# A change to a kernel

A Trainium2 kernel in raw Bass for eight cores. Each change is traced through the code before it is run; then its result is given, and at the end why.

## The inputs

From the reference program:

~~~python
kernel_name = 'mk_prb_d1_jaxref_2048_b23f8f'
def setup_inputs(seed: int = 0):
    np.random.seed(seed)
    _w = jnp.asarray
    def _L0_attn_setup():
        import jax, jax.numpy as jnp
        import numpy as np
        B, T, HID = (2, 2048, 2048)
        H, KV, D = (32, 8, 64)
        G = H // KV
        WINDOW = 256
        THETA = 10000.0
        def _rotate_half(u):
            u1, u2 = (u[..., :D // 2], u[..., D // 2:])
            return jnp.concatenate([-u2, u1], axis=-1)
        key = jax.random.key(seed)
        ks = jax.random.split(key, 10)
        s_in = 1.0 / np.sqrt(HID)
        s_o = 1.0 / np.sqrt(H * D)
        return {'x': jax.random.normal(ks[0], (B, T, HID), jnp.float32), 'Wq': jax.random.normal(ks[1], (HID, H * D), jnp.float32) * s_in, 'bq': jax.random.normal(ks[2], (H * D,), jnp.float32) * 0.01, 'Wk': jax.random.normal(ks[3], (HID, KV * D), jnp.float32) * s_in, 'bk': jax.random.normal(ks[4], (KV * D,), jnp.float32) * 0.01, 'Wv': jax.random.normal(ks[5], (HID, KV * D), jnp.float32) * s_in, 'bv': jax.random.normal(ks[6], (KV * D,), jnp.float32) * 0.01, 'Wo': jax.random.normal(ks[7], (H * D, HID), jnp.float32) * s_o, 'bo': jax.random.normal(ks[8], (HID,), jnp.float32) * 0.01, 'sinks': jax.random.normal(ks[9], (H,), jnp.float32) * 0.1}
    _L0_attn_in = _L0_attn_setup()
    def _L0_ffn_setup():
        import jax, jax.numpy as jnp
        import numpy as np
        EPS = 1e-05
        def _quant_weight(w):
            scale = jnp.mean(jnp.abs(w)) + EPS
            wq = jnp.clip(jnp.round(w / scale), -1.0, 1.0)
            return (wq, scale)
        def _quant_act(x):
            s = jnp.max(jnp.abs(x), axis=-1, keepdims=True) / 127.0 + EPS
            xq = jnp.clip(jnp.round(x / s), -128.0, 127.0)
            return (xq, s)
        def _qlinear(x, w):
            wq, ws = _quant_weight(w)
            xq, xs = _quant_act(x)
            y = jnp.einsum('bsi,oi->bso', xq, wq)
            return y * xs * ws
        key = jax.random.key(seed)
        k1, k2, k3, k4 = jax.random.split(key, 4)
        H, I = (2048, 8192)
        x = jax.random.normal(k1, (4, 4096, H), dtype=jnp.float32)
        w_gate = jax.random.normal(k2, (I, H), dtype=jnp.float32) * (1.0 / np.sqrt(H))
        w_up = jax.random.normal(k3, (I, H), dtype=jnp.float32) * (1.0 / np.sqrt(H))
        w_down = jax.random.normal(k4, (H, I), dtype=jnp.float32) * (1.0 / np.sqrt(I))
        return {'x': x, 'w_gate': w_gate, 'w_up': w_up, 'w_down': w_down}
    _L0_ffn_in = _L0_ffn_setup()
    _d = {
        "L0_attn_x": _L0_attn_in["x"],
        "L0_attn_Wq": _L0_attn_in["Wq"],
        "L0_attn_bq": _L0_attn_in["bq"],
        "L0_attn_Wk": _L0_attn_in["Wk"],
        "L0_attn_bk": _L0_attn_in["bk"],
        "L0_attn_Wv": _L0_attn_in["Wv"],
        "L0_attn_bv": _L0_attn_in["bv"],
        "L0_attn_Wo": _L0_attn_in["Wo"],
        "L0_attn_bo": _L0_attn_in["bo"],
        "L0_attn_sinks": _L0_attn_in["sinks"],
        "L0_ffn_w_gate": _L0_ffn_in["w_gate"],
        "L0_ffn_w_up": _L0_ffn_in["w_up"],
        "L0_ffn_w_down": _L0_ffn_in["w_down"],
    }
    _x0 = _d["L0_attn_x"]
    _d["L0_attn_x"] = jax.random.normal(jax.random.fold_in(jax.random.key(seed), 1), (8, 2048, 2048), dtype=_x0.dtype)
    del _x0
    return _d
~~~

## The kernel

This version passes the check below. Parts that the changes do not touch are left out, as marked.

~~~python
import numpy as np
import ml_dtypes
import concourse.bass as bass
import concourse.mybir as mybir
from concourse.bass_utils import run_bass_kernel_spmd
from contextlib import ExitStack
F32 = mybir.dt.float32
BF16 = mybir.dt.bfloat16
F8 = mybir.dt.float8e4
AX = mybir.AxisListType.X
AF = mybir.ActivationFunctionType
OP = mybir.AluOpType
# ... lines 13 to 41 left out
def build_nc(T):
# ... lines 43 to 49 left out
        return nc.dram_tensor(name, shape, dt, kind="ExternalInput").ap()
    def scrd(name, shape, dt):
        return nc.dram_tensor(name, shape, dt, kind="Internal").ap()
# ... lines 53 to 59 left out
    c.wg_d = din("wg_r", [32, 128, 4096]); c.wu_d = din("wu_r", [32, 128, 4096])
# ... lines 61 to 74 left out
    def gsb(name, shape, dt):
        return c.ges.enter_context(nc.sbuf_tensor(name, shape, dt))
    c.sem = lambda name: c.ges.enter_context(nc.semaphore(name))
    class DQ:
        def __init__(self, name, nslots):
            self.sems = [c.sem(f"{name}{i}") for i in range(nslots)]
            self.tot = [0] * nslots
        def inc(self, inst, slot=0):
            inst.then_inc(self.sems[slot], 16)
            self.tot[slot] += 16
            return (slot, self.tot[slot])
        def wait(self, eng, mark):
# ... lines 87 to 93 stand in the diff
    c.on1_t = gsb("on1_t", [1, 128], F32)
    c.bq_t = gsb("bq_t", [128, HDCN], F32)
    c.bk_t = gsb("bk_t", [128, 4], F32)
    c.dum = gsb("dum", [128, 8], F32)
    c.eps_t = gsb("eps_t", [128, 1], F32)
# ... lines 99 to 106 left out
def _attn(c):
    nc, blk, T, TCN = c.nc, c.blk, c.T, c.TCN
    cur = [(nc.sbuf_base + 31) // 32 * 32]
    def at(name, shape, dt, nbytes, off=None):
        if off is None:
            off = cur[0]
            cur[0] += (nbytes + 31) // 32 * 32
        return nc.alloc_sbuf_tensor_at(name, shape, dt, offset=off)
# ... lines 115 to 127 left out
    wst = [at(f"wst{i}", [128, 1024], F32, 4096) for i in range(2)]
    wH = [at(f"wH{i}", [128, 2048], BF16, 4096) for i in range(2)]
    wL = [at(f"wL{i}", [128, 2048], BF16, 4096) for i in range(2)]
# ... lines 131 to 152 left out
    oH = [at(f"oH{i}", [128, 512], BF16, 1024) for i in range(2)]
    oL = [at(f"oL{i}", [128, 512], BF16, 1024) for i in range(2)]
    kcH = at("kcH", [128, 1024], BF16, 2048)
# ... lines 156 to 162 stand in the diff
    es1.close()
    es = ExitStack()
    psm = lambda n, s, d=F32: es.enter_context(nc.psum_tensor(n, s, d))
    pS = [psm("pS0", [128, 1024]), psm("pS1", [128, 1024])]
    pP = psm("pP", [128, 1024])
# ... lines 168 to 174 stand in the diff
    t_lq = c.sem("t_lq"); s_lh = c.sem("s_lh"); s_lq = c.sem("s_lq")
    s_ll = c.sem("s_ll"); v_ll = c.sem("v_ll"); v_own = c.sem("v_own"); v_cst = c.sem("v_cst")
    s_wh = c.sem("s_wh"); v_wl = c.sem("v_wl")
# ... lines 178 to 184 left out
    v_z1 = c.sem("v_z1"); s_z1 = c.sem("s_z1")
    mk = {}
    NU = 256
    NG = 261
    G_PRE = (128, 129, 130)
    def unit_of(G):
        if 0 <= G < 128:
            return G
        if 131 <= G < 259:
            return G - 3
        return None
# ... lines 196 to 202 left out
        U = unit_of(G)
# ... lines 204 to 214 left out
    for h in range(2):
        for b in range(16):
            g = b // 4
            q = [(h, "Q", b + 1, 0), (h, "Q", b + 1, 1)]
            if b == 15:
                fill = ([(1, "K", 0, 0), (1, "K", 0, 1), (1, "Q", 0, 0)]
                        if h == 0 else [])
            elif g == 3:
                fill = q
            elif b % 4 == 0:
                fill = q + [(h, "K", g + 1, 0)]
            elif b % 4 == 1:
                fill = [q[0], (h, "K", g + 1, 1), q[1]]
            elif b % 4 == 2:
                fill = q + [(h, "V", g + 1, 0)]
            else:
                fill = [q[0], (h, "V", g + 1, 1), q[1]]
            if h == 0 and b == 0:
                fill = fill[2:]
# ... lines 234 to 245 left out
    end_g = {}
    for h in range(2):
        for b in range(16):
            n = len(bj[h, b])
            for i, j in enumerate(bj[h, b]):
                end_g[j] = g_of(h * 128 + b * 8) + (8 * (i + 1) + n - 1) // n - 1
    for i, j in enumerate(pre1):
        end_g[j] = G_PRE[i]
    jend = {}
    for j, G in end_g.items():
        jend.setdefault(G, []).append(j)
    wblk, wlast = [], {}
    for j, (h, kind, i, ch) in enumerate(jobs):
        if (h, kind, i) not in wlast:
            wblk.append((h, kind, i))
        wlast[h, kind, i] = j
    widx = {w: n for n, w in enumerate(wblk)}
# ... lines 263 to 269 stand in the diff
    def unit(U):
        h, r = U // 128, U % 128
# ... lines 272 to 277 stand in the diff
            if t >= 3:
                eng.wait_ge(v_xn, t - 2)
            mk["x", t] = qX.inc(eng.dma_start(
                out=xb[t % 3][:], in_=c.x_d[t * 128:(t + 1) * 128, :]), t % 3)
        for t in range(2):
            load_x(t)
        for dst, src in [(c.idb_t, c.idb_d), (c.idf_t, c.idf_d), (c.RT_t, c.RT_d),
# ... lines 285 to 292 stand in the diff
                mk["w", i] = qW.inc(eng.dma_start(
                    out=wst[i % 2][:],
                    in_=c.wqkv_d[w_src(n), :, hf * 1024:(hf + 1) * 1024]), i % 2)
        def load_trig(h, ch):
            qT.inc(eng.dma_start(out=cosT[:, ch * 512:(ch + 1) * 512],
                                 in_=c.cos_d[:, (2 * h + ch) * 512:
                                             (2 * h + ch + 1) * 512]), ch)
            mk["trig", h, ch] = qT.inc(eng.dma_start(
                out=sinT[:, ch * 512:(ch + 1) * 512],
                in_=c.sin_d[:, (2 * h + ch) * 512:(2 * h + ch + 1) * 512]), ch)
# ... lines 303 to 322 left out
        for ch in range(2):
            load_trig(0, ch)
        for t in range(TCN + 1):
# ... lines 326 to 333 left out
            if t in (2, 5, 10, 12, 14):
                load_w({2: 1, 5: 2, 10: 3, 12: 4, 14: 5}[t])
        for s in range(2):
# ... lines 337 to 356 stand in the diff
                    eng.wait_ge(t_job, j + 1)
                    for x, d in ((xnh, c.xnh_d), (xnl, c.xnl_d)):
                        mk["xr", ch] = qXr.inc(eng.dma_start(
                            out=x[:, ch * 8192:(ch + 1) * 8192], in_=d[ch]), ch)
            for j in jend.get(G - 3, []):
                h, kind, i, ch = jobs[j]
                if h == 0 and kind == "Q" and i == 15:
                    eng.wait_ge(v_r, j + 1)
                    load_trig(1, ch)
            U = unit_of(G - 2)
            if U is not None and U % 4 == 3:
# ... lines 368 to 371 left out
                for d, o in ((c.oh_d, oH), (c.ol_d, oL)):
                    mk["o", U // 4] = qO.inc(eng.dma_start(
# ... lines 374 to 386 stand in the diff
        def done(ins):
            nown[0] += 1
            ins.then_inc(v_own, 1)
# ... lines 390 to 395 stand in the diff
        def bn(t):
            st = lst[t % 4]
            qX.wait(eng, mk["x", t])
# ... lines 399 to 404 left out
        def ln(t):
# ... lines 406 to 411 left out
            eng.tensor_scalar(out=xn[t % 2][:], in0=xb[t % 3][:], scalar1=mv[:, 0:1],
                              scalar2=mv[:, 3:4], op0=OP.subtract,
                              op1=OP.mult).then_inc(v_xn, 1)
            eng.wait_ge(v_xn, t + 1)
            done(eng.tensor_reduce(out=mv[:, 4:5], in_=xn[t % 2][:], axis=AX, op=OP.max,
                                   apply_absolute_value=True))
# ... lines 418 to 423 left out
        def ln_q(t):
# ... lines 425 to 427 left out
            eng.tensor_scalar(out=xn[t % 2][:], in0=xn[t % 2][:],
                              scalar1=lmv[t % 4][:, 5:6], scalar2=C23, op0=OP.mult,
                              op1=OP.add).then_inc(v_xq, 1)
        def ln_out(t):
            s, tl = t // 4, t % 4
            if t >= 9:
                qNs.wait(eng, mk["ns", t - 1, 1])
# ... lines 435 to 437 left out
                    "p (e x) -> p e x", e=16)[:, 0:8, tl * 128:(tl + 1) * 128]
            else:
# ... lines 440 to 454 stand in the diff
                eng.wait_ge(t_job, j + 1)
                if j >= 2:
# ... lines 457 to 459 left out
                eng.tensor_tensor(out=rb[j % 2][:].rearrange("p (t x) -> p t x", t=4),
                                  in0=pf[j % 2][:].rearrange("p (t x) -> p t x", t=4),
                                  in1=bsl, op=OP.add).then_inc(v_r, 1)
# ... lines 463 to 467 left out
            qT.wait(eng, mk["trig", h, ch])
            if j >= 1:
                eng.wait_ge(v_r, j)
            eng.tensor_tensor(out=rt2[:], in0=pf[j % 2][:],
                              in1=sinT[:, ch * 512:(ch + 1) * 512],
                              op=OP.mult).then_inc(v_jf, 1)
            eng.wait_ge(v_jf, j + 1)
            eng.wait_ge(p_cos, k + 1)
            eng.tensor_tensor(out=rb[j % 2][:], in0=rb[j % 2][:], in1=rt2[:],
                              op=OP.add).then_inc(v_r, 1)
        def job_out(j):
            h, kind, i, ch = jobs[j]
            if kind == "Q":
                hi, lo = qH[i % 2], qL[i % 2]
            elif kind == "K":
                hi, lo = kH[i % 2], kL[i % 2]
            else:
                hi, lo = vH[i % 2], vL[i % 2]
            sl = slice(ch * 512, (ch + 1) * 512)
            eng.wait_ge(s_hi, j + 1)
            eng.tensor_tensor(out=lo[:, sl], in0=rb[j % 2][:], in1=hi[:, sl],
                              op=OP.subtract).then_inc(v_fin, 1)
        bn(0)
        bn(1)
        for t in range(TCN + 1):
            if t < TCN:
                ln(t)
# ... lines 495 to 501 stand in the diff
                job_out(t - 9)
            if t in (6, 8):
# ... lines 504 to 510 left out
        def p_lo(U):
# ... lines 512 to 514 left out
            eng.tensor_tensor(
# ... lines 516 to 518 left out
                op=OP.subtract).then_inc(v_pl, 1)
# ... lines 520 to 533 left out
        def recips(U):
            for hd in range(2):
                eng.wait_ge(s_ex, 2 * U + hd + 1)
                eng.reciprocal(out=smt[U % 2][:, 4 + hd:5 + hd],
                               in_=smt[U % 2][:, 2 + hd:3 + hd]).then_inc(v_rc, 1)
        def o_lo(U):
            k = (U // 4) % 2
            sl = slice((U % 4) * 128, (U % 4 + 1) * 128)
            eng.wait_ge(s_oh, U + 1)
            eng.tensor_tensor(out=oL[k][:, sl],
                              in0=pP[:, 0:128],
                              in1=oH[k][:, sl], op=OP.subtract).then_inc(v_ol, 1)
        for G in range(-1, NG):
            pu, ns = prev_u(G), next_s(G)
            if pu is not None:
# ... lines 549 to 572 stand in the diff
    @blk.scalar
    def _(eng):
        eng.wait_ge(v_cst, 1)
        def std(t):
            eng.wait_ge(v_bn, t + 1)
            eng.activation(out=lmv[t % 4][:, 2:3], in_=lmv[t % 4][:, 1:2], func=AF.Sqrt,
                           bias=c.eps_t[:], scale=1.0).then_inc(s_std, 1)
        def x_hi(t):
# ... lines 581 to 584 left out
            eng.activation(out=xhb[t % 2][:], in_=xn[t % 2][:], func=AF.Copy, bias=0.0,
                           scale=1.0).then_inc(s_xh, 1)
        def x_q(t):
# ... lines 588 to 590 left out
            eng.activation(out=xqb[:], in_=xn[t % 2][:], func=AF.Copy, bias=-C23,
                           scale=1.0).then_inc(s_xq, 1)
        def half_of(ap, e0):
            return ap.rearrange("p (e x) -> p e x", e=16)[:, e0:e0 + 8, :]
        def ln_hi(t):
            s, tl = t // 4, t % 4
            for i in range(2):
# ... lines 598 to 601 left out
                else:
                    if i == 0 and t >= 9:
                        qNs.wait(eng, mk["ns", t - 1, 0])
                    dst = half_of(sth[:], 8 * i)
                eng.activation(out=dst, in_=pln[i][:].rearrange("p (e x) -> p e x", e=8),
                               func=AF.Copy, bias=0.0, scale=1.0).then_inc(s_lh, 1)
        def ln_lo(t):
# ... lines 609 to 613 left out
            else:
                if t >= 9:
                    qNs.wait(eng, mk["ns", t - 1, 1])
                dst = half_of(stl[:], 8)
            eng.activation(out=dst, in_=pln[3][:].rearrange("p (e x) -> p e x", e=8),
                           func=AF.Copy, bias=0.0, scale=1.0).then_inc(s_ll, 1)
        def ln_xq(t):
            for i in range(2):
                eng.wait_ge(t_lq, 2 * t + i + 1)
                if i == 0 and t >= 2:
                    qXs.wait(eng, mk["xs", t - 2])
# ... lines 625 to 640 stand in the diff
                return
            k = qk_idx[j]
            bias = c.bq_t[:, i:i + 1] if kind == "Q" else c.bk_t[:, i:i + 1]
            eng.wait_ge(t_job, j + 1)
            if j >= 2 and j - 2 in qk_idx:
                eng.wait_ge(t_rt, qk_idx[j - 2] + 1)
                eng.wait_ge(p_cos, qk_idx[j - 2] + 1)
            eng.activation(out=qs[j % 2][:], in_=pf[j % 2][:], func=AF.Identity,
                           bias=bias, scale=1.0).then_inc(s_qs, 1)
        def job_hi(j):
            h, kind, i, ch = jobs[j]
            sl = slice(ch * 512, (ch + 1) * 512)
# ... lines 653 to 658 left out
            else:
                hi = (kH if kind == "K" else vH)[i % 2]
                if h == 0 and i == 1:
                    for r in range(2):
                        qNs.wait(eng, mk["ns", TCN - 1, r])
                n = 128 * h + 32 * (i - 1)
                if n > 0:
                    eng.wait_ge(t_s if kind == "K" else t_av, n)
                if h == 1 or i >= 2:
                    eng.wait_ge(p_car, min(i - 1, 4) if h == 0 else 4)
            eng.activation(out=hi[:, sl], in_=rb[j % 2][:], func=AF.Copy, bias=0.0,
                           scale=1.0).then_inc(s_hi, 1)
        std(0)
        std(1)
        for t in range(TCN + 1):
# ... lines 674 to 679 left out
                std(t + 2)
            if t < TCN:
                ln_hi(t)
# ... lines 683 to 689 stand in the diff
                job_hi(t - 8)
            if t in (5, 6):
                q_in(t - 5)
            if t >= 9 and t - 7 < NPRE:
                q_in(t - 7)
        def p_hi(U):
# ... lines 696 to 700 left out
            eng.activation(
                out=ptH[U % 2][:].rearrange("p (h x) -> p h x", h=2)[:, :, c0:384],
                in_=pP[:].rearrange("p (h x) -> p h x", h=2)[:, :, c0:384],
                func=AF.Copy, bias=0.0, scale=1.0).then_inc(s_ph, 1)
        def exps(U):
# ... lines 706 to 710 left out
            for hd in range(2):
                eng.activation(out=pb[U % 2][:, hd * 392 + c0:hd * 392 + 385],
                               in_=pS[U % 2][:, hd * 512 + c0:hd * 512 + 385],
                               func=AF.Exp, bias=smt[U % 2][:, hd:hd + 1], scale=1.0,
                               accum_out=smt[U % 2][:, 2 + hd:3 + hd]).then_inc(s_ex, 1)
        def o_hi(U):
            k = (U // 4) % 2
            eng.wait_ge(t_av, U + 1)
            if U >= 8 and U % 4 == 0:
                qO.wait(eng, mk["o", U // 4 - 2])
            eng.activation(out=oH[k][:, (U % 4) * 128:(U % 4 + 1) * 128],
                           in_=pP[:, 0:128],
                           func=AF.Copy, bias=0.0, scale=1.0).then_inc(s_oh, 1)
        for G in range(-1, NG):
# ... lines 725 to 749 stand in the diff
    def _(eng):
        def x_lo(t):
# ... lines 752 to 754 left out
            eng.tensor_tensor(out=xlb[t % 2][:], in0=xn[t % 2][:], in1=xhb[t % 2][:],
                              op=OP.subtract).then_inc(p_xl, 1)
        def cos_part(j):
            if j not in qk_idx:
                return
            h, kind, i, ch = jobs[j]
            eng.wait_ge(s_qs, qk_idx[j] + 1)
            if j >= 2:
                eng.wait_ge(s_hi, j - 1)
                eng.wait_ge(v_fin, j - 1)
            qT.wait(eng, mk["trig", h, ch])
            eng.tensor_tensor(out=rb[j % 2][:], in0=qs[j % 2][:],
                              in1=cosT[:, ch * 512:(ch + 1) * 512],
                              op=OP.mult).then_inc(p_cos, 1)
        def carry(j):
            h, kind, i, ch = jobs[j]
# ... lines 771 to 782 left out
        for t in range(TCN + 1):
            if t < TCN:
                x_lo(t)
            if t in (5, 6):
                cos_part(t - 5)
            if t >= 9 and t - 7 < NPRE:
                cos_part(t - 7)
        def norm(U):
            h, b, tl, t, nk = unit(U)
            c0 = (3 - nk) * 128
            for hd in range(2):
                sl = slice(hd * 392 + c0, hd * 392 + 384)
                eng.wait_ge(v_rc, 2 * U + hd + 1)
                eng.tensor_scalar(out=pb[U % 2][:, sl], in0=pb[U % 2][:, sl],
                                  scalar1=smt[U % 2][:, 4 + hd:5 + hd], scalar2=None,
# ... lines 798 to 807 stand in the diff
                for j in range(NPRE):
                    carry(j)
            for j in jend.get(G - 3, []):
# ... lines 811 to 813 left out
    def _(eng):
        qC.wait(eng, mk["consts"])
        def ln_tr(t, i, src, sem):
# ... lines 817 to 839 left out
        pend = []
        def rope(force=False):
            while pend and (force or pend[0][1] <= 0):
                j = pend.pop(0)[0]
                eng.wait_ge(s_qs, qk_idx[j] + 1)
                eng.matmul(pf[j % 2][:], c.RT_t[:], qs[j % 2][:], start=True,
                           stop=True).then_inc(t_rt, 1)
        def job_begin(j):
# ... lines 848 to 855 stand in the diff
                eng.wait_ge(s_lh, 8 * (ch + 1))
                eng.wait_ge(s_ll, 4 * (ch + 1))
                eng.wait_ge(v_ll, 4 * (ch + 1))
            if h == 1 and kind == "K":
                qXr.wait(eng, mk["xr", ch])
        def job_mm(j, k):
            h, kind, i, ch = jobs[j]
            wi = widx[h, kind, i] % 2
            if kind == "V":
                tl, r = k // 48, k % 48
                kt, ps = r // 3, r % 3
                w = (wL if ps == 1 else wH)[wi][:, kt * 128:(kt + 1) * 128]
                o = ch * 8192 + kt * 512 + tl * 128
                x = (xnl if ps == 2 else xnh)[:, o:o + 128]
# ... lines 870 to 881 stand in the diff
                tot = 192 // per
                if state[1] == 0:
                    job_begin(j)
                n = min(ticks // per, tot - state[1])
                for k in range(state[1], state[1] + n):
                    ins = job_mm(j, k)
                ticks -= n * per
                state[1] += n
# ... lines 890 to 902 stand in the diff
        for t in range(5):
            ln_t(t)
# ... lines 905 to 909 left out
        rope(True)
# ... lines 911 to 972 left out
        def avs(U):
            h, b, tl, t, nk = unit(U)
            g = b // 4
            eng.wait_ge(v_fin, jpos[h, "V", g, tl // 4] + 1)
            eng.wait_ge(v_pl, U + 1)
            for kc in range(3 - nk, 3):
                for ps in range(3):
                    for hd in range(2):
                        sl = tl - 2 + kc
# ... lines 982 to 995 left out
        for G in range(0, NG):
            pu, ns, U = prev_u(G), next_s(G), unit_of(G)
            if G in G_PRE:
                if pu is not None:
                    avs(pu)
                whole(pre1[G - G_PRE[0]])
                if ns is not None:
                    rope(True)
                    scores(ns)
                continue
            if ns is not None:
                scores(ns)
            n, stop_at = 0, 0
            if U is not None:
# ... lines 1010 to 1022 stand in the diff
    es.close()
def _wo(c):
    nc, blk, T, TCN = c.nc, c.blk, c.T, c.TCN
    es = ExitStack()
    sb = lambda n, s, d: es.enter_context(nc.sbuf_tensor(n, s, d))
# ... lines 1028 to 1036 left out
    stg = [sb(f"stg{i}", [128, 2048], F32) for i in range(2)]
# ... lines 1038 to 1042 left out
    s_d = c.sem("s_d"); v_d = c.sem("v_d")
    mk = {}
# ... lines 1045 to 1082 left out
    def _(eng):
        eng.wait_ge(c.phz, PB)
        eng.wait_ge(v_wo, 16)
        for n in range(64):
            if n >= 2 and n % 2 == 0:
                eng.wait_ge(s_d, n // 2)
# ... lines 1089 to 1095 left out
    def _(eng):
        eng.wait_ge(c.phz, PB)
        q_b.wait(eng, mk["bo"])
# ... lines 1099 to 1102 left out
        for t in range(TCN):
            pp = p15[t % 2]
            q_o.wait(eng, mk["o", t])
# ... lines 1106 to 1125 left out
    def _(eng):
        eng.wait_ge(c.phz, PB)
        eng.wait_ge(t_bo, 1)
        eng.tensor_copy(out=bo_b[:], in_=p15[1][:]).then_inc(v_bo, 1)
        for i in range(16):
            eng.wait_ge(s_wo, i + 1)
            sl = slice(i * 2048, (i + 1) * 2048)
            eng.tensor_tensor(out=wol_s[:, sl], in0=stg[i % 2][:], in1=woh_s[:, sl],
                              op=OP.subtract).then_inc(v_wo, 1)
# ... lines 1135 to 1141 stand in the diff
            if t >= 2:
                q_y.wait(eng, mk["y", t - 2])
            eng.tensor_tensor(out=ty[t % 2][:], in0=p15[t % 2][:], in1=bo_b[:],
                              op=OP.add).then_inc(v_y0, 1)
            q_x.wait(eng, mk["x", t])
            eng.wait_ge(v_y0, t + 1)
            eng.tensor_tensor(out=ty[t % 2][:], in0=ty[t % 2][:], in1=xb15[:],
                              op=OP.add).then_inc(v_ty, 1)
        q_y.wait(eng, mk["y", TCN - 2])
        q_y.wait(eng, mk["y", TCN - 1])
        eng.memset(c.dum[:, 1:2], 0.0).then_inc(c.phz, 1)
    @blk.scalar
    def _(eng):
        eng.wait_ge(c.phz, PB)
        for i in range(16):
            q_w.wait(eng, mk["w", i])
            eng.activation(out=woh_s[:, i * 2048:(i + 1) * 2048], in_=stg[i % 2][:],
                           func=AF.Copy, bias=0.0, scale=1.0).then_inc(s_wo, 1)
        for n in range(0, 64, 2):
# ... lines 1161 to 1167 stand in the diff
def _ffn(c):
    nc, blk, T, TCN, SCN = c.nc, c.blk, c.T, c.TCN, c.SCN
    es = ExitStack()
# ... lines 1171 to 1177 left out
    def at(name, shape, dt, nbytes, off=None):
        if off is None:
            off = cur[0]
            cur[0] += (nbytes + 31) // 32 * 32
        return nc.alloc_sbuf_tensor_at(name, shape, dt, offset=off)
# ... lines 1183 to 1225 left out
    mk = {}
# ... lines 1227 to 1282 left out
    def _(eng):
        eng.wait_ge(c.phz, PB)
        def load(tile):
# ... lines 1286 to 1292 left out
            if tile[0] == "w":
                _, g, j = tile
                src = (c.wg_d, c.wu_d)[j % 2][g, :, (j // 2) * 1024:(j // 2 + 1) * 1024]
            elif tile[0] == "d":
                cb, kt = tile[1] // 32, 2 * (tile[1] % 32)
                src = c.wd_d[cb, :, kt * 512:(kt + 2) * 512]
            else:
                _, t, p = tile
                if t % 4 == 0 and p == 0:
                    for i in range(4):
                        q_zs.wait(eng, mk[("z", UL + t + i)])
                src = c.zt_d[t, :, p * 1024:(p + 1) * 1024]
# ... lines 1305 to 1329 left out
        for k in range(NK):
# ... lines 1331 to 1333 left out
            else:
                q_zs.wait(eng, mk[("z", NU - 4 + k)])
# ... lines 1336 to 1352 left out
        q_yo.wait(eng, mk[("o", NK - 2)])
        q_yo.wait(eng, mk[("o", NK - 1)])
    @blk.vector
    def _(eng):
# ... lines 1357 to 1366 left out
        done(eng.tensor_reduce(out=smf[:, 0:3],
                               in_=c.wsum[:].rearrange("p (m x) -> p m x", m=3),
                               axis=AX, op=OP.add))
        self_wait()
        eng.tensor_copy(out=smf[:, 12:13], in_=smf[:, 0:1]).then_inc(v_sc, 1)
        eng.wait_ge(t_sc, 1)
        done(eng.tensor_scalar(out=smf[:, 3:6], in0=pT[:, 0:3],
                               scalar1=float(2.0 ** -24), scalar2=1e-5,
                               op0=OP.mult, op1=OP.add))
        self_wait()
        done(eng.reciprocal(out=smf[:, 6:9], in_=smf[:, 3:6]))
        done(eng.tensor_scalar(out=xsu[:], in0=c.xs_all[:], scalar1=smf[:, 4:5],
                               scalar2=None, op0=OP.mult))
        self_wait()
        done(eng.reciprocal(out=epsz[:], in_=xsu[:]))
        done(eng.tensor_scalar(out=xssw[:], in0=xsu[:], scalar1=smf[:, 5:6],
                               scalar2=None, op0=OP.mult))
        self_wait()
        done(eng.tensor_scalar(out=epsz[:], in0=epsz[:], scalar1=1e-5, scalar2=None,
                               op0=OP.mult))
        self_wait()
        eng.tensor_copy(out=smf[:, 13:14], in_=epsz[:, 0:1]).then_inc(v_sc, 1)
        def quant(tile):
            n = pos[tile]
            col = 8 if tile[0] == "d" else 6 + tile[2] % 2
            q_it.wait(eng, mk[tile])
            eng.tensor_scalar(out=ring[n % 4][:], in0=ring[n % 4][:],
                              scalar1=smf[:, col:col + 1], scalar2=C23,
                              op0=OP.mult, op1=OP.add).then_inc(v_ts, 1)
        def zquant(tile):
            n = pos[tile]
            _, t, p = tile
            q_it.wait(eng, mk[tile])
            sl = mB[:, t * 128:(t + 1) * 128].unsqueeze(1).broadcast_to([128, 8, 128])
            r3 = ring[n % 4][:].rearrange("p (k x) -> p k x", k=8)
            eng.tensor_tensor(out=r3, in0=r3, in1=sl, op=OP.mult).then_inc(v_zt, 1)
# ... lines 1403 to 1409 left out
            eng.tensor_scalar(out=zqT[t % 2][:, p * 1024:(p + 1) * 1024],
                              in0=ring[n % 4][:], scalar1=C23, scalar2=C23,
                              op0=OP.add, op1=OP.subtract).then_inc(v_zq, 1)
# ... lines 1413 to 1430 left out
        def gate(u):
            g, s, b = unit(u)
            eng.wait_ge(t_u, u + 1)
            if u >= 4:
                eng.wait_ge(v_m, u - 3)
                q_zs.wait(eng, mk[("z", u - 4)])
            eng.tensor_tensor(out=za[u % 4][:], in0=pu6[2 * (u % 3)][:],
                              in1=xsB[:, s * 512:(s + 1) * 512],
                              op=OP.mult).then_inc(v_g, 1)
        def zmul(u):
            eng.wait_ge(s_si, u + 1)
            eng.tensor_tensor(out=za[u % 4][:], in0=za[u % 4][:],
                              in1=pu6[2 * (u % 3) + 1][:],
                              op=OP.mult).then_inc(v_z, 1)
# ... lines 1445 to 1452 left out
        def row_scale(s):
            cs = slice(4 * s, 4 * s + 4)
            eng.wait_ge(t_rm, s + 1)
            done(eng.tensor_reduce(out=smf[:, 9:13],
                                   in_=pT[:].rearrange("p (j x) -> p j x", j=4),
                                   axis=AX, op=OP.max))
# ... lines 1459 to 1494 left out
        def yout(k):
            t, cb = grp(k)
            eng.wait_ge(t_k, k + 1)
            q_yl.wait(eng, mk[("y", k)])
# ... lines 1499 to 1518 left out
    def _(eng):
        eng.wait_ge(c.phz, PB)
        eng.wait_ge(v_sc, 2)
        def sign(tile):
# ... lines 1523 to 1538 left out
            eng.activation(out=dst, in_=ring[n % 4][:], func=AF.Sign, bias=nC23[:],
                           scale=1.0, saturate=False).then_inc(s_sg, 1)
        def zabs(u):
            eng.wait_ge(v_z, u + 1)
            eng.activation(out=pu6[2 * (u % 3)][:], in_=za[u % 4][:], func=AF.Abs,
                           bias=0.0, scale=1.0).then_inc(s_ab, 1)
        for j in range(8):
            sign(("w", 0, j))
        for u in range(NU):
# ... lines 1548 to 1551 left out
            eng.activation(out=za[u % 4][:], in_=za[u % 4][:], func=AF.Silu, bias=0.0,
                           scale=smf[:, 3:4]).then_inc(s_si, 1)
# ... lines 1554 to 1701 left out
~~~

## The check

Each version is built for the chip and then run in the instruction-level simulator with its race detector on. The run must end, and the outputs must be finite and agree with the reference within bounds. A version can fail by a data race, a semaphore race, a deadlock, NaN or inf, wrong values, a read of memory that it has not written, or a refusal by the build. The simulator fills memory that was never written with NaN and refuses most reads of bytes that still belong to an earlier tile.

## Change 1, to the kernel above

~~~diff
--- before.py
+++ after.py
@@ -87,7 +87,7 @@
             eng.wait_ge(self.sems[mark[0]], mark[1])
     c.DQ = DQ
     c.xs_all = gsb("xs_all", [128, c.TCN], F32)
-    c.wsum = gsb("wsum", [128, 192], F32)
+    c.wsum = gsb("wsum", [128, 384], F32)
     c.idb_t = gsb("idb_t", [128, 128], BF16)
     c.idf_t = gsb("idf_t", [128, 128], F32)
     c.RT_t = gsb("RT_t", [128, 128], F32)
@@ -156,7 +156,7 @@
     kcL = at("kcL", [128, 1024], BF16, 2048)
     vcH = at("vcH", [128, 1024], BF16, 2048)
     vcL = at("vcL", [128, 1024], BF16, 2048)
-    wsb = [at(f"wsb{i}", [128, 2048], F32, 8192) for i in range(2)]
+    wsb = [at(f"wsb{i}", [128, 1024], F32, 4096) for i in range(4)]
     es1 = ExitStack()
     pln = [es1.enter_context(nc.psum_tensor(f"pln{i}", [128, 1024], BF16))
            for i in range(6)]
@@ -168,7 +168,7 @@
     pf = [psm("pfq0", [128, 512]), psm("pfq1", [128, 512])]
     qC = c.DQ("qC", 1); qX = c.DQ("qX", 3); qW = c.DQ("qW", 2)
     qXs = c.DQ("qXs", 2); qNs = c.DQ("qNs", 2); qXr = c.DQ("qXr", 2)
-    qT = c.DQ("qT", 2); qO = c.DQ("qOs", 2); qZ = c.DQ("qZ", 2)
+    qT = c.DQ("qT", 2); qO = c.DQ("qOs", 2); qZ = c.DQ("qZ", 4)
     v_bn = c.sem("v_bn"); s_std = c.sem("s_std"); v_xn = c.sem("v_xn")
     s_xh = c.sem("s_xh"); p_xl = c.sem("p_xl"); v_xq = c.sem("v_xq")
     s_xq = c.sem("s_xq"); t_lh = c.sem("t_lh"); t_ll = c.sem("t_ll")
@@ -263,7 +263,10 @@
     NW = len(wblk)
     wsplit = {}
     for n in range(6, NW):
-        wsplit.setdefault(end_g[wlast[wblk[n - 2]]] + 1, []).append(n)
+        G0 = end_g[wlast[wblk[n - 2]]]
+        dense = any(g in G_PRE for g in range(G0 - 1, G0 + 5))
+        for hf in range(2):
+            wsplit.setdefault(G0 + (1 if dense else 2 + hf), []).append((n, hf))
     def w_src(n):
         h, kind, i = wblk[n]
         return i if kind == "Q" else (16 + i if kind == "K" else 20 + i)
@@ -272,6 +275,11 @@
         b, tl = r // 8, r % 8
         t = 8 * h + tl
         return h, b, tl, t, min(t, 2) + 1
+    NZ = 256
+    Z_AT = (1, 2, 2, 4, 5, 5, 7, 7)
+    zunit = {}
+    for n in range(NZ):
+        zunit.setdefault(n // 8 * 8 + Z_AT[n % 8], []).append(n)
     @blk.sync
     def _(eng):
         def load_x(t):
@@ -285,8 +293,8 @@
                          (c.on1_t, c.on1_d), (c.bq_t, c.bq_d), (c.bk_t, c.bk_d),
                          (snk, c.sinks_d), (bvB, c.bv_d), (mask2, c.mask_d)]:
             mk["consts"] = qC.inc(eng.dma_start(out=dst[:], in_=src), 0)
-        def load_w(n):
-            for hf in range(2):
+        def load_w(n, halves=(0, 1)):
+            for hf in halves:
                 i = 2 * n + hf
                 if i >= 2:
                     eng.wait_ge(v_wl, i - 1)
@@ -337,20 +345,16 @@
             qXs.wait(eng, mk["xs", TCN - 2 + s])
             qNs.wait(eng, mk["ns", TCN - 1, s])
         def load_z(n):
-            if n >= 2:
-                m = n - 2
-                if m % 2 == 0:
-                    eng.wait_ge(s_z1, m // 2 + 1)
-                else:
-                    eng.wait_ge(v_z1, m // 2 + 1)
-            src = (c.wg_d, c.wu_d)[n // 64][(n % 64) // 2, :,
-                                            (n % 2) * 2048:(n % 2 + 1) * 2048]
-            mk["z", n] = qZ.inc(eng.dma_start(out=wsb[n % 2][:], in_=src), n % 2)
+            if n >= 4:
+                eng.wait_ge((s_z1, v_z1)[n % 2], (n - 4) // 2 + 1)
+            src = (c.wg_d, c.wu_d)[n // 128][(n % 128) // 4, :,
+                                             (n % 4) * 1024:(n % 4 + 1) * 1024]
+            mk["z", n] = qZ.inc(eng.dma_start(out=wsb[n % 4][:], in_=src), n % 4)
         load_w(6)
         for G in range(0, NG):
-            for n in wsplit.get(G - 1, []):
+            for n, hf in wsplit.get(G - 1, []):
                 if n + 1 < NW:
-                    load_w(n + 1)
+                    load_w(n + 1, (hf,))
             for j in jend.get(G - 1, []):
                 h, kind, i, ch = jobs[j]
                 if h == 0 and kind == "Q" and i == 15:
@@ -374,13 +378,14 @@
                         out=d.transpose([1, 0, 2])[:, t - 3:t + 1,
                                                    b * 128:(b + 1) * 128],
                         in_=o[k][:].rearrange("p (t x) -> p t x", t=4)), k)
+            if G == 0:
+                for n in range(3):
+                    load_z(n)
             U = unit_of(G)
-            if U is not None and U >= 128:
-                if U == 128:
-                    load_z(0)
-                    load_z(1)
-                elif U - 128 + 1 < 128:
-                    load_z(U - 128 + 1)
+            if U is not None:
+                for n in zunit.get(U, []):
+                    if n + 3 < NZ:
+                        load_z(n + 3)
     @blk.vector
     def _(eng):
         nown = [0]
@@ -390,6 +395,7 @@
         def own():
             eng.wait_ge(v_own, nown[0])
         eng.memset(c.eps_t[:], 1e-5)
+        eng.memset(c.wsum[:, 320:384], 0.0)
         qC.wait(eng, mk["consts"])
         eng.tensor_scalar(out=c.bq_t[:], in0=c.bq_t[:], scalar1=0.125, scalar2=None,
                           op0=OP.mult).then_inc(v_cst, 1)
@@ -440,15 +446,14 @@
                 dst = stl[:].rearrange("p (e x) -> p e x", e=16)[:, 0:8, :]
             eng.tensor_copy(out=dst, in_=pln[2][:].rearrange(
                 "p (e x) -> p e x", e=8)).then_inc(v_ll, 1)
-        def w_lo(n):
-            for hf in range(2):
-                i = 2 * n + hf
-                sc = 0.125 if wblk[n][1] == "Q" else 1.0
-                sl = slice(hf * 1024, (hf + 1) * 1024)
-                eng.wait_ge(s_wh, i + 1)
-                eng.scalar_tensor_tensor(out=wL[n % 2][:, sl], in0=wst[i % 2][:],
-                                         scalar=sc, in1=wH[n % 2][:, sl], op0=OP.mult,
-                                         op1=OP.subtract, reverse1=False).then_inc(v_wl, 1)
+        def w_lo(n, hf):
+            i = 2 * n + hf
+            sc = 0.125 if wblk[n][1] == "Q" else 1.0
+            sl = slice(hf * 1024, (hf + 1) * 1024)
+            eng.wait_ge(s_wh, i + 1)
+            eng.scalar_tensor_tensor(out=wL[n % 2][:, sl], in0=wst[i % 2][:],
+                                     scalar=sc, in1=wH[n % 2][:, sl], op0=OP.mult,
+                                     op1=OP.subtract, reverse1=False).then_inc(v_wl, 1)
         def rot(j):
             h, kind, i, ch = jobs[j]
             if kind == "V":
@@ -495,7 +500,8 @@
             if 1 <= t <= TCN:
                 ln_out(t - 1)
             if t in (2, 4, 10, 12, 14, 16):
-                w_lo({2: 0, 4: 1, 10: 2, 12: 3, 14: 4, 16: 5}[t])
+                for hf in range(2):
+                    w_lo({2: 0, 4: 1, 10: 2, 12: 3, 14: 4, 16: 5}[t], hf)
             if t in (7, 9):
                 job_out((t - 7) // 2)
             if t >= 11 and t - 9 < NPRE:
@@ -549,24 +555,25 @@
                 p_lo(pu)
             if ns is not None and G not in G_PRE:
                 row_max(ns)
-                recips(ns)
             if pu is not None:
                 o_lo(pu)
+            if ns is not None and G not in G_PRE:
+                recips(ns)
+            for j in jend.get(G - 2, []):
+                job_out(j)
             for j in jend.get(G - 1, []):
                 rot(j)
-            for j in jend.get(G - 2, []):
-                job_out(j)
-            for n in wsplit.get(G, []):
-                w_lo(n)
+            for n, hf in wsplit.get(G, []):
+                w_lo(n, hf)
             if ns is not None and G in G_PRE:
                 row_max(ns)
                 recips(ns)
-            U = unit_of(G)
-            if U is not None and U >= 128 and U % 2 == 1:
-                n = U - 128
-                qZ.wait(eng, mk["z", n])
-                eng.tensor_reduce(out=c.wsum[:, n:n + 1], in_=wsb[n % 2][:], axis=AX,
-                                  op=OP.add, apply_absolute_value=True).then_inc(v_z1, 1)
+            for n in zunit.get(unit_of(G), []):
+                if n % 2 == 1:
+                    qZ.wait(eng, mk["z", n])
+                    eng.tensor_reduce(out=c.wsum[:, n:n + 1], in_=wsb[n % 4][:], axis=AX,
+                                      op=OP.add,
+                                      apply_absolute_value=True).then_inc(v_z1, 1)
         for k in range(2):
             qO.wait(eng, mk["o", NU // 4 - 2 + k])
         eng.memset(c.dum[:, 1:2], 0.0).then_inc(c.phz, 1)
@@ -625,16 +632,15 @@
                 eng.activation(out=half_of(stx[t % 2][:], 8 * i),
                                in_=pln[4 + i][:].rearrange("p (e x) -> p e x", e=8),
                                func=AF.Copy, bias=0.0, scale=1.0).then_inc(s_lq, 1)
-        def w_hi(n):
+        def w_hi(n, hf):
             if n >= 2:
                 eng.wait_ge(t_job, wlast[wblk[n - 2]] + 1)
-            for hf in range(2):
-                i = 2 * n + hf
-                sc = 0.125 if wblk[n][1] == "Q" else 1.0
-                qW.wait(eng, mk["w", i])
-                eng.activation(out=wH[n % 2][:, hf * 1024:(hf + 1) * 1024],
-                               in_=wst[i % 2][:], func=AF.Copy, bias=0.0,
-                               scale=sc).then_inc(s_wh, 1)
+            i = 2 * n + hf
+            sc = 0.125 if wblk[n][1] == "Q" else 1.0
+            qW.wait(eng, mk["w", i])
+            eng.activation(out=wH[n % 2][:, hf * 1024:(hf + 1) * 1024],
+                           in_=wst[i % 2][:], func=AF.Copy, bias=0.0,
+                           scale=sc).then_inc(s_wh, 1)
         def q_in(j):
             h, kind, i, ch = jobs[j]
             if kind == "V":
@@ -683,7 +689,8 @@
             if 1 <= t <= TCN:
                 ln_xq(t - 1)
             if t in (1, 3, 9, 11, 13, 15):
-                w_hi({1: 0, 3: 1, 9: 2, 11: 3, 13: 4, 15: 5}[t])
+                for hf in range(2):
+                    w_hi({1: 0, 3: 1, 9: 2, 11: 3, 13: 4, 15: 5}[t], hf)
             if t in (6, 8):
                 job_hi((t - 6) // 2)
             if t >= 10 and t - 8 < NPRE:
@@ -725,25 +732,24 @@
             pu, ns = prev_u(G), next_s(G)
             if pu is not None:
                 p_hi(pu)
+            for j in jend.get(G - 1, []):
+                q_in(j)
+            if pu is not None:
+                o_hi(pu)
             if ns is not None and G not in G_PRE:
                 exps(ns)
-            if pu is not None:
-                o_hi(pu)
-            for j in jend.get(G, []):
-                q_in(j)
-            for j in jend.get(G - 1, []):
+            for j in jend.get(G - 2, []):
                 job_hi(j)
-            for n in wsplit.get(G, []):
-                w_hi(n)
+            for n, hf in wsplit.get(G, []):
+                w_hi(n, hf)
             if ns is not None and G in G_PRE:
                 exps(ns)
-            U = unit_of(G)
-            if U is not None and U >= 128 and U % 2 == 0:
-                n = U - 128
-                qZ.wait(eng, mk["z", n])
-                eng.activation(out=wsb[n % 2][:], in_=wsb[n % 2][:], func=AF.Abs,
-                               bias=0.0, scale=1.0,
-                               accum_out=c.wsum[:, n:n + 1]).then_inc(s_z1, 1)
+            for n in zunit.get(unit_of(G), []):
+                if n % 2 == 0:
+                    qZ.wait(eng, mk["z", n])
+                    eng.activation(out=wsb[n % 4][:], in_=wsb[n % 4][:], func=AF.Abs,
+                                   bias=0.0, scale=1.0,
+                                   accum_out=c.wsum[:, n:n + 1]).then_inc(s_z1, 1)
         eng.activation(out=c.dum[:, 0:1], in_=c.eps_t[:], func=AF.Copy, bias=0.0,
                        scale=0.0).then_inc(c.phz, 1)
     @blk.gpsimd
@@ -798,10 +804,10 @@
                                   op0=OP.mult).then_inc(p_nm, 1)
         for G in range(-1, NG):
             ns = next_s(G)
+            for j in jend.get(G - 1, []):
+                cos_part(j)
             if ns is not None and G not in G_PRE:
                 norm(ns)
-            for j in jend.get(G, []):
-                cos_part(j)
             if ns is not None and G in G_PRE:
                 norm(ns)
             if G == 0:
@@ -848,8 +854,9 @@
             h, kind, i, ch = jobs[j]
             n = widx[h, kind, i]
             if ch == 0:
-                eng.wait_ge(s_wh, 2 * n + 2)
-                eng.wait_ge(v_wl, 2 * n + 2)
+                both = 2 if kind == "V" else 1
+                eng.wait_ge(s_wh, 2 * n + both)
+                eng.wait_ge(v_wl, 2 * n + both)
             if j >= 2:
                 eng.wait_ge(v_jf, j - 1)
             if h == 0 and j < 4:
@@ -870,12 +877,16 @@
                 return eng.matmul(pf[j % 2][:, tl * 128:(tl + 1) * 128], x, w,
                                   start=(r == 0), stop=(r == 47))
             kt, ps = k // 3, k % 3
+            if ch == 0 and k == 24:
+                n = widx[h, kind, i]
+                eng.wait_ge(s_wh, 2 * n + 2)
+                eng.wait_ge(v_wl, 2 * n + 2)
             w = (wL if ps == 2 else wH)[wi][:, kt * 128:(kt + 1) * 128]
             o = ch * 8192 + kt * 512
             x = (xnl if ps == 1 else xnh)[:, o:o + 512]
             return eng.matmul(pf[j % 2][:], w, x, start=(k == 0), stop=(k == 47))
         state = [0, 0]
-        def fill(ticks, stop_at):
+        def fill(ticks, stop_at, ropes=True):
             while ticks > 0 and state[0] < stop_at:
                 j = state[0]
                 per = 1 if jobs[j][1] == "V" else 4
@@ -890,13 +901,15 @@
                 if state[1] == tot:
                     ins.then_inc(t_job, 1)
                     state[0], state[1] = j + 1, 0
-                    for p in pend:
-                        p[1] = 0
+                    if ropes:
+                        for p in pend:
+                            p[1] = 0
                     if j in qk_idx:
                         pend.append([j, 1])
-            rope()
-            for p in pend:
-                p[1] -= 1
+            if ropes:
+                rope()
+                for p in pend:
+                    p[1] -= 1
         def whole(j):
             for _ in range(4):
                 fill(48, j + 1)
@@ -1010,13 +1023,15 @@
                 own = bj[U // 128, (U % 128) // 8]
                 if own:
                     n, stop_at = 8 * len(own), own[-1] + 1
-            fill(n, stop_at)
+            fill(n, stop_at, False)
+            if jend.get(G - 1):
+                rope(True)
             if pu is not None:
                 avs(pu)
-            fill(n, stop_at)
+            fill(n, stop_at, False)
             if U is not None:
                 transp(U)
-            fill(n, stop_at)
+            fill(n, stop_at, False)
         eng.wait_ge(s_oh, NU)
         eng.wait_ge(v_ol, NU)
         eng.transpose(pS[0][:, 0:128], c.idf_t[:], c.idf_t[:]).then_inc(c.phz, 1)
@@ -1135,7 +1150,7 @@
         for t in range(TCN):
             for n in (4 * t + 1, 4 * t + 3):
                 q_d.wait(eng, mk["d", n])
-                eng.tensor_reduce(out=c.wsum[:, 128 + n:129 + n], in_=stg[n % 2][:],
+                eng.tensor_reduce(out=c.wsum[:, 256 + n:257 + n], in_=stg[n % 2][:],
                                   axis=AX, op=OP.add,
                                   apply_absolute_value=True).then_inc(v_d, 1)
             eng.wait_ge(t_y, t + 1)
@@ -1161,7 +1176,7 @@
             q_d.wait(eng, mk["d", n])
             eng.activation(out=stg[n % 2][:], in_=stg[n % 2][:], func=AF.Abs, bias=0.0,
                            scale=1.0,
-                           accum_out=c.wsum[:, 128 + n:129 + n]).then_inc(s_d, 1)
+                           accum_out=c.wsum[:, 256 + n:257 + n]).then_inc(s_d, 1)
         eng.activation(out=c.dum[:, 0:1], in_=c.eps_t[:], func=AF.Copy, bias=0.0,
                        scale=0.0).then_inc(c.phz, 1)
     es.close()
~~~

### Trace

Step 1. Inventory, in diff order.
- `c.wsum` grows from 192 to 384 columns (768 B more per partition).
- `wsb` becomes four tiles of 4096 B instead of two of 8192 B; `qZ` gets 4 slots.
- `wsplit` now holds `(n, hf)`, with half `hf` at `G0+2+hf`, or both at `G0+1` when dense.
- `zunit` spreads 256 z-chunks over units 0..255.
- `load_w` takes halves; `load_z` has four slots and runs three chunks ahead.
- Vector: memset of `wsum[:, 320:384]`; `w_lo` per half; `recips` after `o_lo`; `job_out` before `rot`; odd z-chunks.
- Scalar: `w_hi` per half; `q_in` moves to `jend[G-1]`, `job_hi` to `jend[G-2]`, `exps` after `o_hi`; even z-chunks.
- GpSimd: `cos_part` moves to `jend[G-1]`, before `norm`.
- PE: a split weight wait at `k == 24`; `fill(..., ropes)`; `rope(True)` after the first fill.
- `_wo`: `wsum` base moves from 128 to 256.

Step 2. `wsum`. Chunks 0..127 come from `wg`, 128..255 from `wu`, and `_wo` writes `256+n` for n = 0..63. The FFN reduce views `"p (m x) -> p m x", m=3`, so x = 128: the groups are 0..127, 128..255 and 256..383. Are columns 320..383 ever unwritten? `eng.memset(c.wsum[:, 320:384], 0.0)` fills them on Vector, before a later Vector instruction signals `v_cst`. Each weight is 32·128·4096 = 2^24 values, matching `2.0 ** -24`, and 128 chunks of 1024 columns cover 32·4096 columns. All three sums are whole. The space total cannot be formed; `wsb` keeps its 16384 B.

Step 3. z ring. At G = 0, chunks 0, 1, 2 load into slots 0, 1, 2. At unit 1 (n = 0) chunk 3 loads without a wait. At unit 2 (n = 1, 2), `load_z(4)` waits `s_z1 >= 1` (chunk 0, Scalar, unit 1) and `load_z(5)` waits `v_z1 >= 1` (chunk 1, Vector, same unit). In general chunk m waits for count `(m-4)//2+1` on the engine that consumed m-4, the previous holder of its slot. Is a chunk issued before its consumer? Chunk 3 is used at unit 4 and issued at 1; 5 at unit 5, issued at 2; 7 at unit 7, issued at 5; 9 at unit 10, issued at 7. The last is 255 at unit 255, issued at n = 252 (unit 252+1 = 253). SP may stall to the end of a G, but the consumers at that G need only earlier loads. Each slot has its own semaphore, as the Trainium skill's DMA page asks for in-flight buffers. `wsb` takes its space from `cur` in the printed line; whether that space aliases an earlier buffer is not visible.

Step 4. Job timetable. A three-job block does 72 ticks per G against 192 per job, so jobs end at local 2, 5, 7; a two-job block ends at 3, 7. Block h=0, b=15 gives 122, 125, 127. The contents of `pre1` are left out; the `b == 15` list names (1,K,0,*) and (1,Q,0,0), and the remaining half-1 start jobs would be (1,Q,0,1), (1,V,0,0), (1,V,0,1) at 128, 129, 130.

Step 5. Weight halves. Are `s_wh` and `v_wl` still increments in index order? For Q1, K1, Q2 the last ends are b0+5, b1+5, b1+7, so the halves fall at b0+7, b0+8; then b1+7, b2+0; then b2+1, b2+2. Strictly ascending. Near the pre-jobs: G0 = 119 gives 121, 122; G0 = 125 is dense, both at 126; 128 gives 129; 130 gives 131. Ascending again. `load_w(n + 1, (hf,))` waits `v_wl >= 2n+hf+1`, which is exactly `w_lo(n, hf)`, the last reader of `wst[hf]`. V1's halves load at SP iterations b2+0 and b2+1, and are consumed at b2+1 and b2+2.

Step 6. PE use. Q2 ch0 starts at b1+0 and waits `2n+1`; half 0 was made at b0+7. Columns from 1024 are first used at kt = 8, k = 24, and `eng.wait_ge(s_wh, 2 * n + 2)` plus its `v_wl` twin stand there. With 18 matmuls per G, k = 24 falls at b1+1, after half 1 at b1+0. V waits for both at once because its chunks sweep all kt. ch1 follows ch0 on the same queue. Overwriting slot n-2 is held by `eng.wait_ge(t_job, wlast[wblk[n - 2]] + 1)`, kept before each half.

Step 7. Does the later `q_in` deadlock PE? In a normal G, PE does scores(ns), fill, `rope(True)`, avs(pu). Scalar does p_hi(pu), `q_in`, o_hi(pu), exps(ns). Rope waits only on `q_in`, which precedes o_hi, and p_hi needs the previous G's transpose. Avs needs p_lo on Vector, which follows p_hi. Then o_hi, exps, recips and norm follow without a backward edge. Rot(j) needs rope and `cos_part`, and GpSimd does `cos_part` before `norm`. The chain is acyclic.

Step 8. Could `rope(True)` force a job just ended in the same G's first fill, whose `q_in` is one G later? That needs ends in consecutive normal Gs; the gaps are at least 2. Could job j+2 begin before rope(j)? In the normal Gs it begins when j+1 ends, at least 2 G after j, while rope(j) is in the next G.

Step 9. Pre-phase. Q00 ends at 127 with `pend = 1`, not decremented. At 128 the first 48-tick fill decrements it, the second ropes it; its `q_in` is at Scalar 128, behind only p_hi(127). Q01 ropes after the first fill at 129 against `q_in` at Scalar 129. At 130 `rope(True)` would hang if `pre1[2]` were a Q or K job: its `q_in` would come at 131, behind exps(128), which needs the scores after that rope. Were it (1,Q,0,0), though, its `job_out`, at `jend.get(G - 2)` in the passing code also, would come at Vector 132, after row_max(128) at 130 needs its scores. So V is the consistent reading, and `pend` is empty at 130. This rests partly on the omitted definition.

Step 10. `job_hi` one G later. Q00's `job_hi` and `job_out` fall at 129, in time for scores(128) at 130. V00's fall at 131, before avs(128) at 132. A Q ch1 that ends at b+7 finishes at (b+1)+1, before unit tl = 4 is scored at (b+1)+3. `rb[j%2]` reuse keeps `s_hi` and `v_fin >= j-1` in `cos_part`, and Vector's `job_out` of V00's predecessor Q00 falls at 129, ahead of rot(V00) at 130. Carries at `G-3` still follow `job_hi`.

Step 11. PSUM. q_in's read of `pf` precedes rope through `s_qs`; rot follows `t_rt`; the next job waits `v_jf`. `pP` passes p_hi, p_lo, avs, o_hi, o_lo by semaphores. Moving `exps` changes only its place in Scalar's queue.

Step 12. Weighing. No printed line gives a fault. The riskiest new access is the early use of half a weight block, closed by the `k == 24` waits; next is the forced rope at G = 130, which holds if the last pre-job is V. The forecast is a pass, with residual risk of a deadlock in the omitted schedule lines.

Verdict before the run: it passes the check (chance of passing: 80 in 100).

### Result

The version passed the check. It also gave the right result on a Trainium2 chip.

## Why change 1 passed

A near version deadlocked:

~~~text
DeadlockException: Deadlock detected!
simulate(): machine quiescent with 5 timeline(s) still parked — deadlock:
  Core 0: PE waits for ACT, ACT waits for PE.
  Core 0: PE is stuck at I-13188 (EventSemaphore, just before kernel.py:851): s_qs (Sem140) is 8 and must be >= 9. ACT I-6135 (Activation, kernel.py:654) would add 1, but comes 6 instructions after I-6129, where ACT is stuck; 71 more instructions would add to it.
  Core 0: ACT is stuck at I-6129 (EventSemaphore, just before kernel.py:708): t_t (Sem153) is 13 and must be >= 14. PE I-13199 (Matmult, kernel.py:979) would add 1, but comes 11 instructions after I-13188, where PE is stuck; 242 more instructions would add to it.
[cut]
~~~

From that version to this one:

~~~diff
--- before.py
+++ after.py
@@ -887,5 +887,5 @@
             return eng.matmul(pf[j % 2][:], w, x, start=(k == 0), stop=(k == 47))
         state = [0, 0]
-        def fill(ticks, stop_at):
+        def fill(ticks, stop_at, ropes=True):
             while ticks > 0 and state[0] < stop_at:
                 j = state[0]
@@ -902,11 +902,13 @@
                     ins.then_inc(t_job, 1)
                     state[0], state[1] = j + 1, 0
-                    for p in pend:
-                        p[1] = 0
+                    if ropes:
+                        for p in pend:
+                            p[1] = 0
                     if j in qk_idx:
                         pend.append([j, 1])
-            rope()
-            for p in pend:
-                p[1] -= 1
+            if ropes:
+                rope()
+                for p in pend:
+                    p[1] -= 1
         def whole(j):
             for _ in range(4):
@@ -1022,11 +1024,13 @@
                 if own:
                     n, stop_at = 8 * len(own), own[-1] + 1
-            fill(n, stop_at)
+            fill(n, stop_at, False)
+            if jend.get(G - 1):
+                rope(True)
             if pu is not None:
                 avs(pu)
-            fill(n, stop_at)
+            fill(n, stop_at, False)
             if U is not None:
                 transp(U)
-            fill(n, stop_at)
+            fill(n, stop_at, False)
         eng.wait_ge(s_oh, NU)
         eng.wait_ge(v_ol, NU)
~~~

The easiest place to break is where PE waits for Scalar inside a `G`. Scalar now runs `q_in` for `jend.get(G - 1, [])`, after `p_hi(pu)`, so a job that ends in one `G` gets its `s_qs` only after that `G`'s `transp` has let `p_hi` through. PE must therefore not rope a job before the `transp` of the `G` in which the job ends.

The near version did. A three-job block gives 24 ticks per `fill`, so its second job (done at 384 ticks) ends on the 16th call, the first `fill` of local 5. That call lowered `pend` to 0, and the second `fill` roped, before `transp`. The message fits `G` = 13: PE wants `s_qs` 9 (`qk_idx` 8), ACT wants `t_t` 14 for `p_hi(13)`, and each increment lies behind the other's stall. `prev_u` and the lines that raise and await `t_t` are not printed; the ids support the reading.

The first job ends on call 8, and its rope comes in the third `fill`, after `transp`. The third job ropes in the next `G`. Neither hangs.

In this version `fill(n, stop_at, False)` never ropes; `if jend.get(G - 1): rope(True)` ropes one `G` later, after `p_hi`'s transpose has been issued. The rule comes from the code, and the message confirms the cycle.

The trace in hindsight. Step 7 decided it: "Rope waits only on q_in, which precedes o_hi, and p_hi needs the previous G's transpose". Step 8 completed it with gaps of at least 2 between job ends in the normal Gs, so the forced rope there never meets a job just ended. Step 7 did not ask what roping inside the second `fill` would do, and step 12 ranked the `k == 24` waits above the rope; the near run shows the rope was the place that had broken. Step 9 rested on a guess at `pre1`, and steps 7, 9 and 10 on the left-out `prev_u` and `next_s`. The pass settles the residual deadlock doubt for this schedule; the chip run gave the right result too.

To carry over. When a producer step is moved one iteration later on one in-order engine, list every wait for it on the other engines and check at each call site, for each job end within an iteration, that the wait does not precede work which the producer's queue needs first.
